# A change to a kernel

A Trainium2 kernel in raw Bass. Each change is traced through the code before it is run; then its result is given, and at the end why.

## The kernel

This version passes the check below. Lines that stand in the diff are not repeated here, as marked.

~~~python
from contextlib import ExitStack
import numpy as np
import concourse.bass as bass
# ... lines 4 to 10 stand in the diff
P = 128
NS, C, L = 128, 64, 1024
# ... lines 13 to 31 stand in the diff
AGG = -(-(C + 1) // AO)
AGG_OUT = [min(AO, C - AO * a) for a in range(AGG)]
MLP_PARTS = {"condt": NS, "w0": D, "w1": D, "w2": KE, "b0": 1, "b1": 1, "fside": 1,
             "smask": 2,
             "parity": 2,
             "pairs": NP,
# ... lines 38 to 44 stand in the diff
            return ctx.enter_context(nc.sbuf_tensor(name, shape, dt))
        def ps(name, shape):
# ... lines 47 to 61 stand in the diff
        wlo = sb("wlo", [P, 2, G, P], F32R)
        wsum = wraw[:, 0:2 * G].rearrange("p (b g) c -> p b g c", b=2)
        residual = wraw[:, 2 * G:]
        mixw = sb("mixw", [AO * EX, AGG, P])
        mlps = sb("mlps", [P, MLP_COLS])
        cut = dict(zip(MLP_PARTS, np.cumsum([0, *MLP_PARTS.values()])))
# ... lines 68 to 74 stand in the diff
        expv = sb("expv", [P, KE])
        att = sb("att", [P, AO, EX])
# ... lines 77 to 96 stand in the diff
        ycol_made = sem("ycol_made")
        ynat_made = sem("ynat_made")
        mixv_made = sem("mixv_made")
        gam_mm = sem("gam_mm")
# ... lines 101 to 107 stand in the diff
        act_mlp = sem("act_mlp")
        soft = sem("soft")
        beta_mm = sem("beta_mm")
# ... lines 111 to 224 stand in the diff
            act.wait_ge(mm, 1)
# ... lines 226 to 315 stand in the diff
            dve.wait_ge(mm, 3)
            nc.vector.tensor_reduce(negmax[:], sps[:, 2 * NS:2 * NS + KE], AX.X, ALU.max, negate=True).then_inc(soft, 1)
            dve.wait_ge(w_hi, 1)
            nc.vector.tensor_tensor(wlo[:], wsum, whi[:].bitcast(F32), ALU.subtract).then_inc(w_lo, 1)
            dve.wait_ge(act_mlp, 3)
            nc.vector.reciprocal(erec[:], esum[:]).then_inc(soft, 1)
            nc.vector.tensor_copy(att[:, :, 2 * KE], parity[:, 0:1].broadcast_to([P, AO])).then_inc(soft, 1)
            dve.wait_ge(soft, 2)
# ... lines 324 to 356 stand in the diff
                if a >= 2:
                    pe.wait_ge(agg_out, a - 1)
                n = min(AO, C + 1 - AO * a)
# ... lines 360 to 405 stand in the diff
            nc.tensor.matmul(sps[:, NS:2 * NS], w1s, h1[:], start=True, stop=True).then_inc(mm, 1)
            pe.wait_ge(act_mlp, 2)
            nc.tensor.matmul(sps[:, 2 * NS:2 * NS + KE], h2[:], w2s, start=True, stop=False)
            nc.tensor.matmul(sps[:, 2 * NS:2 * NS + KE], ones[0:1], b2s[0:1], start=False, stop=True).then_inc(mm, 1)
            pe.wait_ge(cw_in, 16)
            for k in range(2):
                last = nc.tensor.matmul(gps[:, NP:2 * NP], cws[:, k], condt[:, k::2], start=k == 0, stop=k == 1)
            last.then_inc(beta_mm, 1)
            pe.wait_ge(w_hi, 1)
            conv(0, 0, 0)
            pe.wait_ge(soft, 5)
            nc.tensor.matmul(sps[0:AO * EX, 3 * NS:3 * NS + NP], att[:].rearrange("p o e -> p (o e)"), pairs,
                             start=True, stop=True).then_inc(mm, 1)
            for g in range(1, G):
                conv(0, 0, g)
            pe.wait_ge(soft, 6)
            pe.wait_ge(mix_in, 16)
            for a in range(AGG):
                if a in (3, 5, 7):
# ... lines 425 to 481 stand in the diff
    mix_w[:, :C + 1] = np.concatenate([experts, identity])
    mix_w = mix_w.reshape(EX, AGG, AO, P).transpose(2, 0, 1, 3).reshape(AO * EX, AGG, P)
    mlp = np.zeros((P, MLP_COLS), np.float32)
# ... lines 485 to 498 stand in the diff
    args = [nc.dram_tensor(n, v.shape, mybir.dt.from_np(v.dtype), kind="ExternalInput").ap() for n, v in arrays.items()]
    args.append(nc.dram_tensor("out", (NS, C, L), F32, kind="ExternalOutput").ap())
    build(nc, *args)
    r = run_bass_kernel_spmd(nc, [arrays], core_ids=[0])
    return r.results[0]["out"]
~~~

## The check

Each version is built for the chip and then run in the instruction-level simulator with its race detector on. The run must end, and the outputs must be finite and agree with the reference within bounds. A version can fail by a data race, a semaphore race, a deadlock, NaN or inf, wrong values, a read of memory that it has not written, or a refusal by the build. The simulator fills memory that was never written with NaN and refuses most reads of bytes that still belong to an earlier tile. The race detector takes semaphore waits and drains, with what follows from them, as order. Queue order serves between TensorE's matmuls and transposes, except in the row-tile case below; on another engine it does not order a compute instruction's write after an earlier compute instruction's read, whatever the distance. It also counts as data races, when nothing orders them, two engines on one PSUM bank and 32-partition quadrant, reads included; two matmuls from different row tiles of one tiling mode into one bank and quadrant; and two Pool instructions in which different Q7 cores both read or both write the same 16 partitions, the cores being counted from each operand's start partition. A wait on an engine's compute instruction covers its earlier compute instructions. Most reads of SBUF or PSUM bytes last written under another tensor's name are refused, padding included.

## Change 1, to the kernel above

~~~diff
--- before.py
+++ after.py
@@ -4,7 +4,6 @@
 from concourse import mybir
 F32 = mybir.dt.float32
 F32R = mybir.dt.float32r
-I32 = mybir.dt.int32
 ALU = mybir.AluOpType
 ACT = mybir.ActivationFunctionType
 AX = mybir.AxisListType
@@ -13,19 +12,18 @@
 G, TAPS, PAD = 4, 9, 4
 CG = C // G
 KQ = 4
+CC = CG // KQ
 PH = 8
-NJ = L // PH
-JB = NJ // 32
-CC = CG // KQ
-SG = 2 * G
-S = 4
-NB = NS // S
+S = 8
+NU = NS // S
+NB = 2 * NU
 PR = S // 2
 NP = NS // 2
+H = L // 2
+NJ = H // PH
 KE = 8
 D = 128
-XW = PAD + L
-TJ = NJ + 1
+XW = L + 2 * PAD
 BANK = 512
 EX = 2 * KE + 1
 AO = P // EX
@@ -38,7 +36,7 @@
              "turn": AO,
              "ones": P, "b2": KE}
 MLP_COLS = sum(MLP_PARTS.values())
-def build(nc, x, conv_w, mlp, cond_w, mix_w, edge_bits, out):
+def build(nc, x, conv_w, mlp, cond_w, mix_w, out):
     ctx = ExitStack()
     with ctx:
         def sb(name, shape, dt=F32):
@@ -47,15 +45,14 @@
             return ctx.enter_context(nc.psum_tensor(name, shape, F32))
         def sem(name):
             return ctx.enter_context(nc.semaphore(name))
-        xin = [sb(f"xin{i}", [P, PR, XW]) for i in range(2)]
-        xcol = sb("xcol", [P, JB, PH, CC, PR, SG])
-        xph = [sb(f"xph{i}", [P, S, G, TJ]) for i in range(2)]
-        xhi = [sb(f"xhi{i}", [P, S, G, TJ], F32R) for i in range(2)]
-        xlo = [sb(f"xlo{i}", [P, S, G, TJ], F32R) for i in range(2)]
-        ycol = sb("ycol", [P, PR * JB, PH * CC, 2, G])
-        ynat = [sb(f"ynat{i}", [P, PR, L]) for i in range(2)]
+        xin = [sb(f"xin{i}", [P, CC, XW]) for i in range(2)]
+        xph = [sb(f"xph{i}", [P, NJ + 1, S * G]) for i in range(2)]
+        xhi = [sb(f"xhi{i}", [P, NJ + 1, S * G], F32R) for i in range(2)]
+        xlo = [sb(f"xlo{i}", [P, NJ + 1, S * G], F32R) for i in range(2)]
+        ycol = sb("ycol", [P, 2, NJ // 16, PH // 2, 2, 2, G, CC])
+        ynat = [sb(f"ynat{i}", [P, PH // 2, 2, NJ, 2, 2]) for i in range(2)]
         zout = [sb(f"zout{i}", [P, PR, L]) for i in range(2)]
-        mixt = sb("mixt", [P, CG, G, NP])
+        mixt = sb("mixt", [P, C, NP])
         mixv = [sb(f"mixv{i}", [P, PR, P]) for i in range(2)]
         wraw = sb("wraw", [P, 2 * G + 2, P])
         whi = sb("whi", [P, 2, G, P], F32R)
@@ -68,7 +65,6 @@
         condt, w0s, w1s, w2s, b0s, b1s, fsides, smask, parity, pairs, turn, ones, b2s = (
             mlps[:, cut[n]:cut[n] + MLP_PARTS[n]] for n in MLP_PARTS)
         cws = sb("cws", [P, 2, P])
-        ebits = sb("ebits", [P, 2], I32)
         warm = sb("warm", [P, 1])
         h1, h2 = sb("h1", [P, NS]), sb("h2", [P, NS])
         negmax, esum, erec = sb("negmax", [P, 1]), sb("esum", [P, 1]), sb("erec", [P, 1])
@@ -77,20 +73,16 @@
         attt = sb("attt", [AO * EX, AO, NP])
         beta = sb("beta", [P, 2, NP])
         gam = [sb(f"gam{i}", [P, PR]) for i in range(2)]
-        yps = [ps(f"yps{g}", [P, 2, PR * NJ]) for g in range(G)]
-        zps = ps("zps", [P, L])
+        yps = [ps(f"yps{g}", [P, BANK]) for g in range(G)]
+        zps = ps("zps", [P, 2 * BANK])
         gps = ps("gps", [P, BANK])
         sps = ps("sps", [P, BANK])
         x_in = [sem(f"x_in{i}") for i in range(2)]
         x_first = sem("x_first")
         z_out = [sem(f"z_out{i}") for i in range(2)]
-        mlp_in, cw_in, w_in, e_in, mix_in = (sem(n) for n in (
-            "mlp_in", "cw_in", "w_in", "e_in", "mix_in"))
-        wrapped_0 = sem("wrapped_0")
-        wrapped = sem("wrapped")
-        cols_made = sem("cols_made")
+        mlp_in, cw_in, w_in, mix_in = (sem(n) for n in ("mlp_in", "cw_in", "w_in", "mix_in"))
+        zeroed = sem("zeroed")
         turned = sem("turned")
-        edged = sem("edged")
         hi_made = sem("hi_made")
         lo_made = sem("lo_made")
         conv_done = sem("conv_done")
@@ -101,7 +93,6 @@
         gam_made = sem("gam_made")
         mix_done = sem("mix_done")
         z_made = sem("z_made")
-        zeroed = sem("zeroed")
         w_sum = sem("w_sum")
         w_hi, w_lo = sem("w_hi"), sem("w_lo")
         mm = sem("mm")
@@ -111,114 +102,119 @@
         beta_made = sem("beta_made")
         agg_mm = sem("agg_mm")
         agg_out = sem("agg_out")
-        def x_rows(t, pair):
-            return t.rearrange("(n s) (g c) l -> n c (s g) l", s=2, g=G)[bass.ds(pair, 1)].rearrange(
-                "n c q l -> (n c) q l")
-        def yflat(g):
-            return yps[g][:].rearrange("p s j -> p (s j)")
+        def x_block(u, k, t):
+            return x.rearrange("(u t s) (g k c) l -> u t k (s g) c l", t=2, s=S // 2, k=KQ, c=CC)[
+                bass.ds(u, 1), t, k].rearrange("u q c l -> (u q) c l")
+        def x_places(slot, k, t):
+            return xin[slot][32 * k + t:32 * k + 32:2]
+        def z_rows(u, o):
+            return out.rearrange("(b s) c l -> b (s c) l", s=2)[bass.ds(PR * u + o, 1)].rearrange("b p l -> (b p) l")
+        def columns(v, g, b):
+            return v.rearrange("p j (s g t) -> p g j s t", g=G, t=2)[:, g, b:b + NJ]
         block = ctx.enter_context(nc.Block())
         @block.sync
         def _(sp):
-            def load(n, slot):
-                if not (isinstance(n, int) and n < 2):
-                    sp.wait_ge(cols_made, 2 * n - 2)
-                for r in range(PR):
-                    sp.dma_start(xin[slot][:, r, PAD:], x_rows(x, 2 * n + r)).then_inc(x_in[slot], 16)
-            def store(n, slot, pairs=range(PR)):
-                for r in pairs:
-                    sp.wait_ge(z_made, 2 * n + r + 1)
-                    sp.dma_start(x_rows(out, 2 * n + r), zout[slot][:, r]).then_inc(z_out[slot], 16)
-            for r in range(PR):
-                sp.dma_start(xin[0][:, r, PAD:], x_rows(x, r)).then_inc((x_first, x_in[0])[r], 16)
+            def load(u, slot):
+                if not (isinstance(u, int) and u < 2):
+                    sp.wait_ge(turned, 2 * u - 2)
+                for k in range(KQ):
+                    for t in range(2):
+                        sp.dma_start(x_places(slot, k, t)[:, :, PAD:PAD + L], x_block(u, k, t)).then_inc(x_in[slot], 16)
+            def store(u, slot):
+                for o in range(PR):
+                    sp.wait_ge(z_made, 8 * u + 5 + o)
+                    sp.dma_start(z_rows(u, o), zout[slot][:, o]).then_inc(z_out[slot], 16)
+            for k in range(2):
+                for t in range(2):
+                    sp.dma_start(x_places(0, k, t)[:, :, PAD:PAD + H + PAD],
+                                 x_block(0, k, t)[:, :, 0:H + PAD]).then_inc(x_first, 16)
             sp.dma_start(mlps[:], mlp).then_inc(mlp_in, 16)
-            sp.dma_start(wraw[:], conv_w).then_inc(w_in, 16)
-            load(1, 1)
+            for k in range(KQ):
+                for t in range(2):
+                    sp.dma_start(x_places(0, k, t)[:, :, PAD + H + PAD:PAD + L],
+                                 x_block(0, k, t)[:, :, H + PAD:]).then_inc(x_in[0], 16)
             sp.dma_start(cws[:], cond_w).then_inc(cw_in, 16)
             sp.dma_start(mixw[:], mix_w).then_inc(mix_in, 16)
-            for n in range(2, 6):
-                load(n, n % 2)
+            load(1, 1)
+            load(2, 0)
+            load(3, 1)
             store(0, 0)
-            with sp.Fori(1, NB // 2 - 2) as i:
+            with sp.Fori(1, NU // 2 - 1) as i:
                 for c in range(2):
-                    load(2 * i + c + 4, c)
+                    load(2 * i + c + 2, c)
                     store(2 * i + c - 1, 1 - c)
-            for n in range(NB - 5, NB - 1):
-                store(n, n % 2)
-            store(NB - 1, 1, [0])
+            store(NU - 3, 1)
+            store(NU - 2, 0)
             for h in range(2):
-                sp.wait_ge(z_made, 2 * NB + h)
-                sp.dma_start(x_rows(out, NP - 1)[:, :, BANK * h:BANK * h + BANK],
-                             zout[1][:, 1, BANK * h:BANK * h + BANK]).then_inc(z_out[1], 16)
-            for slot in range(2):
-                sp.wait_ge(z_out[slot], 32 * (NB // 2) + 16 * slot)
+                for o in range(PR):
+                    sp.wait_ge(z_made, 8 * (NU - 1) + PR * h + o + 1)
+                    sp.dma_start(z_rows(NU - 1, o)[:, H * h:H * h + H],
+                                 zout[1][:, o, H * h:H * h + H]).then_inc(z_out[1], 16)
+            sp.wait_ge(z_out[0], 64 * (NU // 2))
+            sp.wait_ge(z_out[1], 64 * (NU // 2) + 64)
         @block.gpsimd
         def _(pool):
             def low(n, slot):
-                for h in range(2):
-                    pool.wait_ge(hi_made, 2 * n + h + 1)
-                    g = slice(2 * h, 2 * h + 2)
-                    nc.gpsimd.tensor_tensor(xlo[slot][:, :, g], xph[slot][:, :, g], xhi[slot][:, :, g].bitcast(F32),
-                                            ALU.subtract).then_inc(lo_made, 1)
-            def matrices(n, slot):
-                if not (isinstance(n, int) and n < 2):
-                    pool.wait_ge(mix_done, 2 * n - 2)
-                for r in range(PR):
+                pool.wait_ge(hi_made, n + 1)
+                nc.gpsimd.tensor_tensor(xlo[slot][:], xph[slot][:], xhi[slot][:].bitcast(F32),
+                                        ALU.subtract).then_inc(lo_made, 1)
+            def matrices(u, slot):
+                if not (isinstance(u, int) and u < 2):
+                    pool.wait_ge(mix_done, 8 * u - 8)
+                for o in range(PR):
                     nc.gpsimd.tensor_tensor(
-                        mixv[slot][:, r].rearrange("p (c s g) -> p c s g", c=CG, s=2),
-                        mixt[:, :, :, bass.ds(2 * n + r, 1)].rearrange("p c g o -> p c o g").broadcast_to([P, CG, 2, G]),
-                        smask.unsqueeze(1).unsqueeze(3).broadcast_to([P, CG, 2, G]),
+                        mixv[slot][:, o].rearrange("p (s c) -> p s c", s=2),
+                        mixt[:, :, bass.ds(PR * u + o, 1)].rearrange("p c b -> p b c").broadcast_to([P, 2, C]),
+                        smask.unsqueeze(2).broadcast_to([P, 2, C]),
                         ALU.mult).then_inc(mixv_made, 1)
             nc.gpsimd.memset(warm[:], 0.0).then_inc(zeroed, 1)
-            for r in range(PR):
-                pool.wait_ge((x_first, x_in[0])[r], 16)
-                nc.gpsimd.tensor_copy(xin[0][:, r, 0:PAD], xin[0][:, r, L:]).then_inc(wrapped_0, 1)
+            for i in range(2):
+                for at in (0, PAD + L):
+                    nc.gpsimd.memset(xin[i][:, :, at:at + PAD], 0.0).then_inc(zeroed, 1)
             low(0, 0)
             low(1, 1)
             pool.wait_ge(agg_out, AGG)
             matrices(0, 0)
             low(2, 0)
             matrices(1, 1)
-            with pool.Fori(1, NB // 2 - 1) as i:
+            low(3, 1)
+            with pool.Fori(1, NU // 2) as i:
                 for c in range(2):
-                    low(2 * i + c + 1, 1 - c)
+                    low(4 * i + 2 * c, 0)
                     matrices(2 * i + c, c)
-            low(NB - 1, 1)
-            matrices(NB - 2, 0)
-            matrices(NB - 1, 1)
+                    low(4 * i + 2 * c + 1, 1)
         @block.scalar
         def _(act):
-            def wrap(n, slot):
-                act.wait_ge(x_in[slot], 16 * n + 16)
-                nc.scalar.activation(xin[slot][:, :, 0:PAD], xin[slot][:, :, L:], ACT.Copy).then_inc(wrapped, 1)
-            def high(n, slot, halves=range(2)):
-                act.wait_ge(edged, n + 1)
-                for h in halves:
-                    if not (isinstance(n, int) and n < 2):
-                        act.wait_ge(conv_done, 4 * n - 6 + 2 * h)
-                    g = slice(2 * h, 2 * h + 2)
-                    nc.scalar.activation(xhi[slot][:, :, g], xph[slot][:, :, g], ACT.Copy).then_inc(hi_made, 1)
-            def bias(n, slot, r):
-                act.wait_ge(gam_mm, 2 * n + r + 1)
-                nc.scalar.activation(gam[slot][:, r:r + 1], gps[:, 2 * slot + r:2 * slot + r + 1], ACT.Identity,
-                                     bias=beta[:, 1, bass.ds(2 * n + r, 1)]).then_inc(gam_made, 1)
-                act.wait_ge(gam_made, 2 * n + r + 1)
-            def place(slot, r, at, product):
-                size = product.shape[1]
-                return nc.scalar.activation(
-                    zout[slot][:, r, at:at + size].rearrange("p (b j q) -> p b q j", j=32, q=PH),
-                    product.rearrange("p (b q j) -> p b q j", j=32, q=PH), ACT.Identity, bias=gam[slot][:, r:r + 1])
-            def evacuate(n, slot, pairs=range(PR)):
-                for r in pairs:
-                    bias(n, slot, r)
-                    act.wait_ge(mix_done, 2 * n + r + 1)
-                    if r == 0 and not (isinstance(n, int) and n < 2):
-                        act.wait_ge(z_out[slot], 32 * (n // 2) if isinstance(n, int) else 16 * n - 16 * slot)
-                    place(slot, r, 0, zps[:]).then_inc(z_made, 1)
+            def high(n, slot):
+                act.wait_ge(turned, n + 1)
+                if not (isinstance(n, int) and n < 2):
+                    act.wait_ge(conv_done, 4 * n - 4)
+                nc.scalar.activation(xhi[slot][:], xph[slot][:], ACT.Copy).then_inc(hi_made, 1)
+            def bias(u, slot, o):
+                act.wait_ge(gam_mm, 4 * u + o + 1)
+                nc.scalar.activation(gam[slot][:, o:o + 1], gps[:, PR * slot + o:PR * slot + o + 1], ACT.Identity,
+                                     bias=beta[:, 1, bass.ds(PR * u + o, 1)]).then_inc(gam_made, 1)
+                act.wait_ge(gam_made, 4 * u + o + 1)
+            def evacuate(u, slot, h):
+                for o in range(PR):
+                    if h == 0:
+                        bias(u, slot, o)
+                    act.wait_ge(mix_done, 8 * u + PR * h + o + 1)
+                    if h == 0 and o == 0 and not (isinstance(u, int) and u < 2):
+                        act.wait_ge(z_out[slot], 32 * u - 32 * slot)
+                    nc.scalar.activation(
+                        zout[slot][:, o, H * h:H * h + H].rearrange("p (j u v) -> p u j v", u=4, v=2),
+                        zps[:, BANK * (o % 2):BANK * (o % 2) + BANK].rearrange("p (u j v) -> p u j v", u=4, v=2),
+                        ACT.Identity, bias=gam[slot][:, o:o + 1]).then_inc(z_made, 1)
             def gather(a):
                 act.wait_ge(agg_mm, a + 1)
-                nc.scalar.activation(mixt[:].rearrange("p c g b -> p (c g b)")[:, AO * NP * a:AO * NP * a + NP * AGG_OUT[a]],
+                nc.scalar.activation(mixt[:].rearrange("p c b -> p (c b)")[:, AO * NP * a:AO * NP * a + NP * AGG_OUT[a]],
                                      zps[:, BANK * (a % 2):BANK * (a % 2) + NP * AGG_OUT[a]], ACT.Copy).then_inc(agg_out, 1)
-            act.dma_start(ebits[:], edge_bits).then_inc(e_in, 16)
+            for k in range(2, KQ):
+                for t in range(2):
+                    act.dma_start(x_places(0, k, t)[:, :, PAD:PAD + H + PAD],
+                                  x_block(0, k, t)[:, :, 0:H + PAD]).then_inc(x_first, 16)
+            act.dma_start(wraw[:], conv_w).then_inc(w_in, 16)
             act.wait_ge(zeroed, 1)
             nc.scalar.activation(warm[:], warm[:], ACT.Gelu)
             act.wait_ge(mlp_in, 16)
@@ -226,90 +222,62 @@
             nc.scalar.activation(h1[:], sps[:, 0:NS], ACT.Gelu, bias=b0s).then_inc(act_mlp, 1)
             act.wait_ge(mm, 2)
             nc.scalar.activation(h2[:], sps[:, NS:2 * NS], ACT.Gelu, bias=b1s).then_inc(act_mlp, 1)
-            high(0, 0, [0])
+            high(0, 0)
             act.wait_ge(w_sum, 1)
             nc.scalar.activation(whi[:], wsum, ACT.Copy).then_inc(w_hi, 1)
             act.wait_ge(soft, 1)
             nc.scalar.activation(expv[:], sps[:, 2 * NS:2 * NS + KE], ACT.Exp, bias=negmax[:],
                                  accum_out=esum[:]).then_inc(act_mlp, 1)
-            wrap(1, 1)
-            high(0, 0, [1])
-            wrap(2, 0)
-            high(1, 1)
             act.wait_ge(beta_mm, 1)
             nc.scalar.activation(beta[:, 0], gps[:, NP:2 * NP], ACT.Identity, bias=fsides).then_inc(beta_made, 1)
-            wrap(3, 1)
+            high(1, 1)
             for a in range(AGG):
                 gather(a)
             last = BANK * ((AGG - 1) % 2) + NP * AGG_OUT[-1]
             nc.scalar.activation(beta[:, 1], zps[:, last:last + NP], ACT.Copy).then_inc(beta_made, 1)
             high(2, 0)
             act.wait_ge(beta_made, 2)
-            def around(n, slot):
-                wrap(n + 4, slot)
-                evacuate(n, slot)
-                high(n + 3, 1 - slot)
-            for n in range(2):
-                around(n, n)
-            with act.Fori(1, NB // 2 - 2) as i:
+            evacuate(0, 0, 0)
+            high(3, 1)
+            evacuate(0, 0, 1)
+            with act.Fori(1, NU - 1, 2) as i:
                 for c in range(2):
-                    around(2 * i + c, c)
-            evacuate(NB - 4, 0)
-            high(NB - 1, 1)
-            evacuate(NB - 3, 1)
-            evacuate(NB - 2, 0, [0])
-            bias(NB - 2, 0, 1)
-            act.wait_ge(mix_done, 2 * NB - 2)
-            place(0, 1, 0, yflat(0))
-            place(0, 1, BANK, yflat(1)).then_inc(z_made, 1)
-            evacuate(NB - 1, 1, [0])
-            bias(NB - 1, 1, 1)
-            for h in range(2):
-                act.wait_ge(mix_done, 2 * NB + h)
-                place(1, 1, BANK * h, yflat(2 + h)).then_inc(z_made, 1)
+                    high(2 * i + 2 * c + 2, 0)
+                    evacuate(i + c, 1 - c, 0)
+                    high(2 * i + 2 * c + 3, 1)
+                    evacuate(i + c, 1 - c, 1)
+            evacuate(NU - 1, 1, 0)
+            evacuate(NU - 1, 1, 1)
         @block.vector
         def _(dve):
-            def columns(n, slot, r):
-                if isinstance(n, int) and n < 1:
-                    dve.wait_ge(wrapped_0, r + 1)
-                elif r == 0:
-                    dve.wait_ge(wrapped, n)
-                    dve.wait_ge(turned, n)
+            def phases(n, slot, h, u_slot):
+                if isinstance(n, int) and n == 0:
+                    dve.wait_ge(zeroed, 5)
+                    dve.wait_ge(x_first, 128)
+                elif h == 0:
+                    dve.wait_ge(x_in[u_slot], 32 * n + 128 - 64 * u_slot)
+                elif isinstance(n, int) and n == 1:
+                    dve.wait_ge(x_in[0], 128)
+                if not (isinstance(n, int) and n < 2):
+                    dve.wait_ge(lo_made, n - 1)
                 nc.vector.transpose(
-                    xcol[:, :, :, :, r].rearrange("q b p c h -> q (b p) c h"),
-                    xin[slot][:, r, 0:L].rearrange("q (b j p) -> q b p j", j=32, p=PH)).then_inc(cols_made, 1)
-            def phases(n, slot):
-                dve.wait_ge(cols_made, 2 * n + 2)
-                if not (isinstance(n, int) and n < 2):
-                    dve.wait_ge(lo_made, 2 * n - 2)
-                nc.vector.transpose(
-                    xph[slot][:, :, :, 0:NJ].rearrange("q s g (b j) -> q b (s g) j", j=32),
-                    xcol[:].rearrange("q b p c r h -> q b (r h) (p c)")).then_inc(turned, 1)
-            def edges(n, slot):
-                v = xph[slot][:].bitcast(I32).rearrange("q s g j -> q j (s g)")
-                dve.wait_ge(turned, n + 1)
-                nc.vector.tensor_tensor(v[:, NJ::-NJ], v[:, 0:1].broadcast_to([P, 2, S * G]),
-                                        ebits[:].unsqueeze(2).broadcast_to([P, 2, S * G]),
-                                        ALU.bitwise_and).then_inc(edged, 1)
+                    xph[slot][:],
+                    xin[u_slot][:, :, H * h:H * h + H + PH].rearrange("q c (j p) -> q j c p", p=PH)).then_inc(turned, 1)
             def y_columns(n, g):
                 dve.wait_ge(conv_done, 4 * n + g + 1)
                 if g == 0 and not (isinstance(n, int) and n < 1):
                     dve.wait_ge(ynat_made, n)
-                nc.vector.transpose(ycol[:, :, :, :, g].rearrange("q b c s -> q s b c"),
-                                    yps[g][:].rearrange("q s (b j) -> q s b j", j=32)).then_inc(ycol_made, 1)
+                nc.vector.transpose(
+                    ycol[:, :, :, :, :, :, g].rearrange("p m j u v s c -> p m s (j u v) c"),
+                    yps[g][:].rearrange("p (j s t) -> p s j t", s=S // 2, t=2)).then_inc(ycol_made, 1)
             def y_natural(n, slot):
                 dve.wait_ge(ycol_made, 4 * n + 4)
                 if not (isinstance(n, int) and n < 2):
-                    dve.wait_ge(mix_done, 2 * n - 2)
-                nc.vector.transpose(ynat[slot].rearrange("q r c -> q (r c)"),
-                                    ycol[:].rearrange("q b c s g -> q (b c s g)")).then_inc(ynat_made, 1)
-            def ahead(n, slot):
-                for r in range(PR):
-                    columns(n, slot, r)
-                phases(n, slot)
-                edges(n, slot)
-            dve.wait_ge(e_in, 16)
-            ahead(0, 0)
+                    dve.wait_ge(mix_done, 4 * n - 4)
+                nc.vector.transpose(
+                    ynat[slot][:].rearrange("p u m (j i) v t -> p (u m j) v i t", i=16),
+                    ycol[:].rearrange("p m j u v s g c -> p u (m j) (v s g c)")).then_inc(ynat_made, 1)
+            phases(0, 0, 0, 0)
             dve.wait_ge(w_in, 16)
             nc.vector.tensor_tensor(wsum, wsum, residual.unsqueeze(2).broadcast_to([P, 2, G, P]),
                                     ALU.add).then_inc(w_sum, 1)
@@ -324,33 +292,26 @@
             for k in range(2):
                 nc.vector.tensor_scalar(att[:, :, KE * k:KE * k + KE], expv[:].unsqueeze(1).broadcast_to([P, AO, KE]),
                                         erec[:], parity[:, k:k + 1], ALU.mult, ALU.mult).then_inc(soft, 1)
-            for r in range(PR):
-                columns(1, 1, r)
+            phases(1, 1, 1, 0)
             dve.wait_ge(mm, 4)
             nc.vector.tensor_tensor(attt[:], sps[0:AO * EX, 3 * NS:3 * NS + NP].unsqueeze(1).broadcast_to([AO * EX, AO, NP]),
                                     turn[0:AO * EX].unsqueeze(2).broadcast_to([AO * EX, AO, NP]), ALU.mult).then_inc(soft, 1)
-            phases(1, 1)
-            edges(1, 1)
-            def step(n, slot, more=True):
+            def step(n, h, u_slot, more=True):
+                y_columns(n, 0)
+                y_columns(n, 1)
                 if more:
-                    columns(n + 2, slot, 0)
-                y_columns(n, 0)
-                if more:
-                    columns(n + 2, slot, 1)
-                for g in range(1, G):
-                    y_columns(n, g)
-                if more:
-                    phases(n + 2, slot)
-                y_natural(n, slot)
-                if more:
-                    edges(n + 2, slot)
-            for n in range(2):
-                step(n, n)
-            with dve.Fori(1, NB // 2 - 1) as i:
+                    phases(n + 2, h, h, u_slot)
+                y_columns(n, 2)
+                y_columns(n, 3)
+                y_natural(n, h)
+            step(0, 0, 1)
+            step(1, 1, 1)
+            with dve.Fori(1, NU - 1, 2) as i:
                 for c in range(2):
-                    step(2 * i + c, c)
-            for n in range(NB - 2, NB):
-                step(n, n % 2, more=False)
+                    for h in range(2):
+                        step(2 * i + 2 * c + h, h, c)
+            for h in range(2):
+                step(NB - 2 + h, h, 0, more=False)
         @block.tensor
         def _(pe):
             def aggregate(a):
@@ -360,46 +321,35 @@
                 nc.tensor.matmul(zps[:, BANK * (a % 2):BANK * (a % 2) + NP * n].rearrange("p (o b) -> p o b", o=n),
                                  mixw[:, a], attt[:, 0:n], start=True, stop=True).then_inc(agg_mm, 1)
             def conv(n, slot, g):
-                if g % 2 == 0:
-                    pe.wait_ge(hi_made, 2 * n + g // 2 + 1)
+                if g == 0:
+                    pe.wait_ge(hi_made, n + 1)
                 if not (isinstance(n, int) and n < 1):
                     pe.wait_ge(ycol_made, 4 * n - 3 + g)
                 for i, (w, v) in enumerate([(whi, xhi), (wlo, xhi), (whi, xlo)]):
                     if i == 1 and isinstance(n, int) and n + g < 1:
                         pe.wait_ge(w_lo, 1)
-                    if i == 2 and g % 2 == 0:
-                        pe.wait_ge(lo_made, 2 * n + g // 2 + 1)
+                    if i == 2 and g == 0:
+                        pe.wait_ge(lo_made, n + 1)
                     for b in range(2):
-                        last = nc.tensor.matmul(yps[g][:].rearrange("p s (r j) -> p s r j", r=PR), w[:, b, g],
-                                                v[slot][:, :, g, b:b + NJ].rearrange("p (r s) j -> p s r j", r=PR),
-                                                start=i + b == 0, stop=i == 2 and b == 1)
+                        last = nc.tensor.matmul(yps[g][:].rearrange("p (j s t) -> p j s t", s=S // 2, t=2), w[:, b, g],
+                                                columns(v[slot][:], g, b), start=i + b == 0, stop=i == 2 and b == 1)
                 last.then_inc(conv_done, 1)
-            def mix(n, slot, r, banks=(), each=False):
-                if r == 0:
-                    pe.wait_ge(ynat_made, n + 1)
-                pe.wait_ge(mixv_made, 2 * n + r + 1)
-                if isinstance(n, int) and n + r < 1:
-                    pe.wait_ge(beta_made, 2)
-                else:
-                    pe.wait_ge(gam_made, 2 * n + r)
-                nc.tensor.matmul(gps[:, 2 * slot + r:2 * slot + r + 1], mixv[slot][:, r], beta[:, 0, bass.ds(2 * n + r, 1)],
-                                 start=True, stop=True).then_inc(gam_mm, 1)
-                if isinstance(n, int) and n == NB - 1 and r == 0:
-                    pe.wait_ge(z_made, 2 * n - 1)
-                elif not banks and not (isinstance(n, int) and n < 1 and r == 0):
-                    pe.wait_ge(z_made, 2 * n + r)
-                for h in range(2):
-                    last = nc.tensor.matmul(yflat(banks[h]) if banks else zps[:, BANK * h:BANK * h + BANK],
-                                            mixv[slot][:, r], ynat[slot][:, r, BANK * h:BANK * h + BANK],
-                                            start=True, stop=True)
-                    if each or h == 1:
-                        last.then_inc(mix_done, 1)
-            def both(n, slot):
-                conv(n, slot, 2)
-                conv(n, slot, 3)
-                for r in range(PR):
-                    mix(n - 1, 1 - slot, r)
-                    conv(n + 1, 1 - slot, r)
+            def mix(u, slot, h, o):
+                if o == 0:
+                    pe.wait_ge(ynat_made, 2 * u + h + 1)
+                if h == 0:
+                    pe.wait_ge(mixv_made, 4 * u + o + 1)
+                    if isinstance(u, int) and u + o < 1:
+                        pe.wait_ge(beta_made, 2)
+                    else:
+                        pe.wait_ge(gam_made, 4 * u + o)
+                    nc.tensor.matmul(gps[:, PR * slot + o:PR * slot + o + 1], mixv[slot][:, o],
+                                     beta[:, 0, bass.ds(PR * u + o, 1)], start=True, stop=True).then_inc(gam_mm, 1)
+                if not (isinstance(u, int) and u + h < 1 and o < 2):
+                    pe.wait_ge(z_made, 8 * u + PR * h + o - 1)
+                nc.tensor.matmul(zps[:, BANK * (o % 2):BANK * (o % 2) + BANK].rearrange("p (v f) -> p v f", v=4),
+                                 mixv[slot][:, o], ynat[h][:, :, o % 2, :, :, o // 2].rearrange("p u j v -> p u (j v)"),
+                                 start=True, stop=True).then_inc(mix_done, 1)
             pe.wait_ge(mlp_in, 16)
             nc.tensor.matmul(sps[:, 0:NS], w0s, condt, start=True, stop=True).then_inc(mm, 1)
             pe.wait_ge(act_mlp, 1)
@@ -425,57 +375,61 @@
                     conv(1, 1, (a - 3) // 2)
                 aggregate(a)
             conv(1, 1, 3)
-            for r in range(PR):
-                mix(0, 0, r)
-                conv(2, 0, r)
-            with pe.Fori(1, NB // 2 - 1) as i:
-                both(2 * i, 0)
-                both(2 * i + 1, 1)
-            both(NB - 2, 0)
-            conv(NB - 1, 1, 2)
-            conv(NB - 1, 1, 3)
-            mix(NB - 2, 0, 0)
-            pe.wait_ge(ycol_made, 4 * NB - 2)
-            mix(NB - 2, 0, 1, banks=(0, 1))
-            mix(NB - 1, 1, 0)
-            mix(NB - 1, 1, 1, banks=(2, 3), each=True)
+            for o in range(PR):
+                mix(0, 0, 0, o)
+            def step(n, u, slot, h):
+                conv(n, 1 - h, 0)
+                conv(n, 1 - h, 1)
+                mix(u, slot, h, 0)
+                conv(n, 1 - h, 2)
+                mix(u, slot, h, 1)
+                conv(n, 1 - h, 3)
+                mix(u, slot, h, 2)
+                mix(u, slot, h, 3)
+            step(2, 0, 0, 1)
+            with pe.Fori(1, NU - 1, 2) as i:
+                for c in range(2):
+                    for h in range(2):
+                        step(2 * i + 2 * c + h + 1, i + c, 1 - c, h)
+            step(NB - 1, NU - 1, 1, 0)
+            for o in range(PR):
+                mix(NU - 1, 1, 1, o)
+_p = np.arange(P)
+K_CH = _p // 4 % 4 * CG + _p // 32 * CC + _p % CC
+K_S = _p // 16 % 2
+M_CH, M_S = _p % C, _p // C
 def constants():
-    k, r = np.arange(P) // 32, np.arange(P) % 32
-    phase, cc = r // CC, r % CC
-    alike = (k[:, None] == k) & (cc[:, None] == cc)
-    gap = phase[:, None] - phase
+    k, r = _p // 32, _p % 32
+    phase_in, cc_in = r % PH, r // PH
+    phase_out, cc_out = r // CC, r % CC
+    alike = (k[:, None] == k) & (cc_in[:, None] == cc_out)
+    gap = phase_in[:, None] - phase_out
     residual = np.stack([alike & (gap == TAPS // 2), alike & (gap + PH == TAPS // 2)], 1)
-    s = np.arange(P) // G % 2
-    smask = s[:, None] == np.arange(2)
+    smask = K_S[:, None] == np.arange(2)
     parity = np.arange(NS)[:, None] % 2 == np.arange(2)
     pairs = np.arange(NS)[:, None] // 2 == np.arange(NP)
     turn = np.arange(P)[:, None] // EX == np.arange(AO)
-    ebits = -np.stack([phase < PAD, phase >= PAD], 1).astype(np.int32)
-    return residual.astype(np.float32), smask, parity, pairs, turn, ebits
-def rows(v):
-    v = v.reshape(-1, G, CG).transpose(0, 2, 1)[:, :, None, :]
-    return np.broadcast_to(v, (v.shape[0], CG, 2, G)).reshape(-1, P)
-def by_sample(v):
-    s = np.arange(P) // G % 2
+    return residual.astype(np.float32), smask, parity, pairs, turn
+def by_sample(v, s):
     return np.stack([np.where(s == k, v, np.zeros_like(v)) for k in range(2)])
 def conv_places(w):
     w = w.reshape(G, KQ, CC, KQ, CC, TAPS).transpose(3, 4, 0, 1, 2, 5)
-    at = np.zeros((KQ, PH, CC, 2, G, KQ, PH, CC), w.dtype)
+    at = np.zeros((KQ, CC, PH, 2, G, KQ, PH, CC), w.dtype)
     for b in range(2):
         for p in range(PH):
             for q in range(PH):
                 if 0 <= p - q + PH * b < TAPS:
-                    at[:, p, :, b, :, :, q, :] = w[..., p - q + PH * b]
+                    at[:, :, p, b, :, :, q, :] = w[..., p - q + PH * b]
     return at.reshape(P, 2 * G, P)
 def kernel(**inputs):
     import concourse.bacc as bacc
     from concourse.bass_utils import run_bass_kernel_spmd
     a = {n: np.asarray(v) for n, v in inputs.items()}
-    residual, smask, parity, pairs, turn, ebits = constants()
-    out_c = a["L1_cond_weight"].reshape(KE, G, CG, C).transpose(0, 2, 1, 3).reshape(KE * C, C)
-    mix_w = by_sample(rows(out_c).reshape(KE, C, P))
-    bias_k = by_sample(rows(a["L1_cond_bias_k"]))[:, :, None]
-    same = rows(np.eye(C, dtype=np.float32).reshape(G, CG, C).transpose(1, 0, 2).reshape(C, C))
+    residual, smask, parity, pairs, turn = constants()
+    out_c = a["L1_cond_weight"].reshape(KE, C, C)[:, :, K_CH]
+    mix_w = by_sample(out_c, K_S)
+    bias_k = by_sample(a["L1_cond_bias_k"][:, M_CH], M_S)[:, :, None]
+    same = np.eye(C, dtype=np.float32)[:, K_CH]
     experts = np.concatenate([mix_w, bias_k], 2).reshape(2 * KE, C + 1, P)
     identity = np.concatenate([same, np.zeros((1, P), np.float32)])[None]
     mix_w = np.zeros((EX, AGG * AO, P), np.float32)
@@ -485,14 +439,14 @@
     at = 0
     for name, v in {
             "condt": a["cond_128"].T, "w0": a["L1_cond_W0"], "w1": a["L1_cond_W1"], "w2": a["L1_cond_W2"],
-            "b0": a["L1_cond_b0"][:, None], "b1": a["L1_cond_b1"][:, None], "fside": rows(a["fside_S_0"]).T,
+            "b0": a["L1_cond_b0"][:, None], "b1": a["L1_cond_b1"][:, None], "fside": a["fside_S_0"][K_CH][:, None],
             "smask": smask, "parity": parity, "pairs": pairs, "turn": turn, "ones": np.ones((1, P)), "b2": a["L1_cond_b2"][None]}.items():
         mlp[:len(v), at:at + MLP_PARTS[name]] = v
         at += MLP_PARTS[name]
     arrays = {
         "x": a["x"], "conv_w": np.concatenate([conv_places(a["L0_cond_weight"]), residual], 1), "mlp": mlp,
-        "cond_w": by_sample(rows(a["L0_cond_c_weight"].T)).transpose(1, 0, 2),
-        "mix_w": mix_w, "ebits": ebits,
+        "cond_w": by_sample(a["L0_cond_c_weight"].T[:, K_CH], K_S).transpose(1, 0, 2),
+        "mix_w": mix_w,
     }
     arrays = {f"in_{n}": np.ascontiguousarray(v) for n, v in arrays.items()}
     nc = bacc.Bacc("TRN2", target_bir_lowering=False, num_devices=1)
~~~

### Trace

1. Diff, in order.
- Constants: S=8, NU=16, NB=32 half-units, PR=4, NP=64, H=512, NJ=64, XW=1032. I32 goes.
- Buffers: `xin`, `xph`, `xhi`, `xlo`, `ycol`, `ynat` and `mixt` are reshaped; `xcol` and `ebits` go. PSUM stays at four `yps`, a two-bank `zps`, `gps`, `sps`.
- Semaphores: `wrapped`, `wrapped_0`, `cols_made`, `edged` and `e_in` go; `zeroed` now counts five.
- SP: loads are eight DMAs per unit; stores are four.
- Pool: pad memsets, whole-tile `low`, new `matrices`.
- ACT: some first loads and `wraw`; `high` per half, `evacuate(u, slot, h)`.
- DVE: one transpose in, two out. PE: `conv`, `mix`, new loop.
- Host: `K_CH`, `K_S`, `M_CH`, `M_S` and new weight layouts.

2. Do the removed semaphores leave a wait behind? All waits on them were in removed blocks. `w_in` now comes from one ACT DMA, count 16, which matches DVE's wait.

3. Is `xin` fully written before unit 0 is turned? `x_first` gets 4 DMAs from SP and 4 from ACT, 128 in all, which is the wait. They cover columns 4..519. Half 0 reads 0..519; columns 0..3 come from a memset, covered by `zeroed` >= 5 (one warm plus four). Half 1 reads 512..1031. Columns 520..1027 come from `x_in[0]` = 8*16 = 128, and `phases(1)` waits for 128; 1028..1031 are memset. The DMAs never touch the pads, so these stay zero, as zero padding needs.

4. Later counts: `32*n+128-64*u_slot`. n=2, slot 1 gives 128; n=4, slot 0 gives 256; n=6, slot 1 gives 256; each is 128 per load on that slot. `load(u)` waits `turned` >= 2u-2, both halves of unit u-2, so neither bytes nor increments of two loads on one semaphore overlap. DVE's loop with i odd uses u_slot=c for unit i+c+1: even for c=0, correct. It prepares up to half 31.

5. Do the DMA patterns keep partitions in dim 0? `x_places` steps two rows in dim 0 with 16 entries. In DRAM, s steps 65536 and g 16384 with count 4, so `(s g)` merges. Partition in the quadrant is 8s+2g+t.

6. Input transpose: 65 blocks, 32 inputs (c,p), give partition 32k+8c+p and free (s,g,t). `columns` picks g and yields [128,64,4,2] = 512 columns, one bank. `conv_places` orders rows (KQ,CC,PH), the same. The tap is p-q+8b; column 8(j+b)+p equals l+tap with PAD=4. `residual` picks tap 4. Values agree.

7. Output transposes. `yps` is streamed s, j-high, (j-low,t); the output goes m, s, (j,u,v), c, so sample-in-four is 2m+s and phase is 2u+v. Stream sizes are 2048 over four banks, 512 each. `y_natural` takes blocks (s,g,c), giving partition 32k+16s+4g+c, exactly `K_S` and `K_CH`. Free is u, m, j, v, t. `mix` takes m=o%2, t=o//2; sample is 4t+2m+s = 2o+s, matching `z_rows`. `zps` order (u,j,v) is placed at 8j+2u+v. All 512 positions are filled.

8. Are these operands legal? The outputs of `y_columns` ([P,2,2,32,4]) and `y_natural` ([P,32,2,16,2]) have four free dimensions. The SBUF page of the Trainium skill describes an operand as step/count pairs in a 4-D layout, the partition count being carried separately, so four fit; it does not state the transpose's own layout. This stays a small open risk. Dim 0 steps one row in both.

9. Matrices: 4u+o is the pair. `mixv` columns are (s c), equal to `M_S`, `M_CH` and the output rows. Aggregation has AO=7, AGG=10, 448 columns at most; the last gives one output plus bias row, 128 columns. `cond_w` and `fside` use K places. The shapes of the inputs `fside_S_0` and `L1_cond_bias_k` are not printed; plain indexing now needs (C,) and (KE,C).

10. xph/xhi/xlo reuse. `high(n)` waits `conv_done` 4n-4, all of conv n-2, which itself waited `lo_made` n-1. `low(n)` follows `hi_made` n+1, so xlo is free. `phases(n)` waits `lo_made` n-1, which implies the ACT read too.

11. PSUM. `conv(n,g)` waits `ycol_made` 4n-3+g, the transpose of the same bank. `mix` with index i=8u+4h+o waits `z_made` >= i-1, so index i-2 in that bank is evacuated; i=0,1 rest on `beta_made` 2 after the gathers. `gps` has PE waiting `gam_made` 4u+o, so ACT's read is over.

12. ynat: `mix_done` 4n-4 covers half n-2. ycol: `ynat_made` n covers its read. mixv: `mix_done` 8u-8 covers unit u-2. The `gam` rewrite by ACT needs more than its queue: `gam_mm` for unit u follows PE mixes that waited `z_made` 8u-2, beyond the reads of unit u-2. Closed.

13. zout: `z_out[slot]` >= 32u-32slot: u=1 gives 0, u=2 gives 64, u=3 gives 64. Stores wait `z_made` 8u+5+o, both halves. The last unit issues eight DMAs; slot 1 ends at 7*64+128 = 576 = 64*8+64.

14. Loops. SP i=1..6 loads 4..15 and stores 1..12; 13, 14, 15 follow. PE loop i=1,3..13 does convs 3..30, mixes 1..14, then conv 31. ACT highs are 4..31. Pool runs low 4..31 and matrices 2..15.

15. Deadlock? ACT `high(2u+2)` needs conv(2u) complete, which lies behind mix(u-1,1,1), needing `z_made` 8u-4, that is evac(u-1,0), already done. `high(2u+3)` needs mix(u,0,1), needing `z_made` 8u: evac(u-1,1), done. `phases(n+2)` needs only low(n), whose high came earlier. Prologue: `load(3,1)` waits `turned` 4, reached in DVE step(1) without any store. evac(2) needs store(0), issued after it. evac(3) needs store(1), behind load(4) on `turned` 6. No cycle.

16. Space: about 33+50+8+16+33+16+4+13 KB plus about 14 for the rest, under 190 KB of roughly 208. Pool operands start at partition 0.

17. Weighing: no fault found. The riskiest access is the second-half read of `xin[0]` at 512..1031, closed by `dve.wait_ge(x_in[0], 128)` after `x_first` 128 and `zeroed` 5. What remains is the four-free-dimension transposes and the host indexing. The forecast is a pass.

Verdict before the run: it passes the check (chance of passing: 77 in 100).

### Result

The version passed the check. It also gave the right result on a Trainium2 chip.

## Why change 1 passed

A near version failed with a data race:

~~~text
PsumBankConflict: PSUM bank conflict (core 0): Activation READ(gps) and the earlier PE WRITE(gps) both use PSUM bank 6, partitions 0-31, and nothing orders them: the earlier instruction is PE instruction #68 and engine Activation is only synchronized with PE instructions through #66.
Prior Instruction I-1069 :  PE Matmult wait:S[mixv_made]>=2 out=[dt.float32@gps_set+1:[[512, 128], [1, 1]]] in=[dt.float32@beta_set+1:[[128, 128], [1, 1]], dt.float32@mixv0_set+128:[[512, 128], [1, 128]]] start_tensor_calc=True stop_tensor_calc=True tile_size=(128, 128) tile_position=(0, 0)  update:S[gam_mm]++1
[cut]
~~~

From that version to this one:

~~~diff
--- before.py
+++ after.py
@@ -342,4 +342,6 @@
                     if isinstance(u, int) and u + o < 1:
                         pe.wait_ge(beta_made, 2)
+                    else:
+                        pe.wait_ge(gam_made, 4 * u + o)
                     nc.tensor.matmul(gps[:, PR * slot + o:PR * slot + o + 1], mixv[slot][:, o],
                                      beta[:, 0, bass.ds(PR * u + o, 1)], start=True, stop=True).then_inc(gam_mm, 1)
~~~

The easiest place to break is `gps`. All columns of `gam` products share one PSUM bank, and `mix` writes column `PR * slot + o` while ACT's `bias` reads the neighbouring one. In this version `pe.wait_ge(gam_made, 4 * u + o)` makes product 4u+o wait until the previous product has been read and its `gam` written.

The near version lacks exactly that `else` branch. Its message names the PE write at `gps_set+1` with `mixv_made>=2`, so u=0, o=1, against an ACT read of `gps` in bank 6. The reader is likely `bias(0, 0, 0)`: it waited `gam_mm` 1, likely PE #66, and nothing orders #68 against it. Disjoint columns do not help; the check and the PSUM page both go by bank and quadrant.

No other wait covers this. `z_made` is skipped when u+h<1 and o<2. Later it asks only for 8u+o-1 at h=0, which proves the evacuation two places back, not the latest `bias`, and it stands after the `gps` product of its own `mix`. At o=0 with u≥1, the preceding mix's `z_made` 8u-2 already lies past the last unit's `bias`, so the wait matters for o=1 to 3.

The PSUM page measured TensorE writes against ScalarE reads on one bank and quadrant as `PSUM_COLLISION`, status 1004. The near version on a chip: not run.

The trace in hindsight. Step 11 decided it: "`gps` has PE waiting `gam_made` 4u+o, so ACT's read is over". It is one clause, and step 17 ranked the `xin[0]` read as riskiest instead; that read is indeed closed by `x_first` 128, `zeroed` 5 and `x_in[0]` 128.

Step 15 is false in "`phases(n+2)` needs only low(n)": at h == 0 it also waits for `x_in[u_slot]`. Those loads wait on earlier `turned` counts and, from unit 4 on, stand in SP's queue behind the store of the unit four back, so no cycle follows.

The other counts recompute correctly, among them 576 for `z_out[1]` and convs 3 to 30 in the PE loop. The pass settles step 8's doubt about transposes with four free dimensions, and step 9's doubt about the unprinted shapes of `fside_S_0` and `L1_cond_bias_k`.

To carry over. When small matmul results share one PSUM bank in different columns, and the loop around them is regrouped, check that each new TensorE write waits for the other engine's read of the previous column, since a wait kept for another bank may lag by a result or more.
